# Re-timing of the attention phase's instruction schedule: projection/PV filler per query tile, transpose spacing, FP4 unpack/save steps, and the GpSimd order of zeroing and decoding

A Trainium2 kernel in raw Bass, reviewed for correctness before it was run.

## The reference

~~~python
import numpy as np
import jax
import jax.numpy as jnp
def _softmax(x, axis=-1):
    return jax.nn.softmax(x, axis=axis)
def _gelu(x):
    return jax.nn.gelu(x, approximate=True)
def _silu(x):
    return jax.nn.silu(x)
def _sigmoid(x):
    return jax.nn.sigmoid(x)
def _layernorm(x, axis=-1, eps=1e-05):
    m = jnp.mean(x, axis=axis, keepdims=True)
    v = jnp.var(x, axis=axis, keepdims=True)
    return (x - m) / jnp.sqrt(v + eps)
def _scatter_add(tgt, idx, src, axis=0):
    return tgt.at[idx].add(src)
def _segment_sum(src, seg, n):
    return jax.ops.segment_sum(src, seg, n)
kernel_name = 'mk_adaln_d1_jaxref_r4_4c21b2'
def setup_inputs(seed: int=0):
    np.random.seed(seed)
    _w = jnp.asarray
    def _L0_attn_setup():
        import jax, jax.numpy as jnp
        import numpy as np
        key = jax.random.key(seed)
        ks = jax.random.split(key, 5)
        B, S, D = (1, 1024, 512)
        H, Dh = (16, 128)
        scale = 1.0 / np.sqrt(D).astype(np.float32)
        return {'x': jax.random.normal(ks[0], (B, S, D), dtype=jnp.float32), 'W_K': jax.random.normal(ks[1], (H, Dh, D), dtype=jnp.float32) * scale, 'W_Q': jax.random.normal(ks[2], (H, Dh, D), dtype=jnp.float32) * scale, 'W_V': jax.random.normal(ks[3], (H, Dh, D), dtype=jnp.float32) * scale, 'W_O': jax.random.normal(ks[4], (D, H * Dh), dtype=jnp.float32) * scale}
    _L0_attn_in = _L0_attn_setup()
    def _L0_ffn_setup():
        import jax, jax.numpy as jnp
        import numpy as np
        _FP4_LUT = jnp.array([0.0, 0.5, 1.0, 1.5, 2.0, 3.0, 4.0, 6.0, -0.0, -0.5, -1.0, -1.5, -2.0, -3.0, -4.0, -6.0], dtype=jnp.float32)
        GROUP_SIZE = 128
        EPS = 1e-06
        def _dequant_fp4(packed_i32, scales_f16, group_size):
            out_f, in_p = packed_i32.shape
            w = packed_i32.astype(jnp.uint32)
            shifts = jnp.arange(8, dtype=jnp.uint32) * 4
            nib = w[:, :, None] >> shifts & jnp.uint32(15)
            vals = _FP4_LUT[nib.astype(jnp.int32)].reshape(out_f, in_p * 8)
            s = scales_f16.astype(jnp.float32).T
            s_full = jnp.repeat(s, group_size, axis=1)
            return vals * s_full
        key = jax.random.key(seed)
        k1, k2, k3, k4, k5 = jax.random.split(key, 5)
        B, S, H, I = (4, 512, 512, 1408)
        x = jax.random.normal(k1, (B, S, H), dtype=jnp.float32)
        gate_up_packed = jax.random.randint(k2, (2 * I, H // 8), 0, 2147483647, dtype=jnp.int32)
        gate_up_scales = jax.random.uniform(k3, (H // GROUP_SIZE, 2 * I), dtype=jnp.float32).astype(jnp.float16)
        down_packed = jax.random.randint(k4, (H, I // 8), 0, 2147483647, dtype=jnp.int32)
        down_scales = jax.random.uniform(k5, (I // GROUP_SIZE, H), dtype=jnp.float32).astype(jnp.float16)
        return {'x': x, 'gate_up_packed': gate_up_packed, 'gate_up_scales': gate_up_scales, 'down_packed': down_packed, 'down_scales': down_scales}
    _L0_ffn_in = _L0_ffn_setup()
    _L0_c = _w((lambda *s: np.random.randn(*s).astype(np.float32) * 0.05)(1, 512))
    _L0_wmod = _w((lambda *s: np.random.randn(*s).astype(np.float32) * 0.05)(512, 6 * 512) * 512 ** (-0.5))
    _d = {'L0_attn_x': _L0_attn_in['x'], 'L0_attn_W_K': _L0_attn_in['W_K'], 'L0_attn_W_Q': _L0_attn_in['W_Q'], 'L0_attn_W_V': _L0_attn_in['W_V'], 'L0_attn_W_O': _L0_attn_in['W_O'], 'L0_ffn_gate_up_packed': _L0_ffn_in['gate_up_packed'], 'L0_ffn_gate_up_scales': _L0_ffn_in['gate_up_scales'], 'L0_ffn_down_packed': _L0_ffn_in['down_packed'], 'L0_ffn_down_scales': _L0_ffn_in['down_scales'], 'L0_c': _L0_c, 'L0_wmod': _L0_wmod}
    _x0 = _d['L0_attn_x']
    _d['L0_attn_x'] = jax.random.normal(jax.random.fold_in(jax.random.key(seed), 1), (1, 2048, 512), dtype=_x0.dtype)
    del _x0
    return _d
def reference(L0_attn_x, L0_attn_W_K, L0_attn_W_Q, L0_attn_W_V, L0_attn_W_O, L0_ffn_gate_up_packed, L0_ffn_gate_up_scales, L0_ffn_down_packed, L0_ffn_down_scales, L0_c, L0_wmod):
    def _L0_attn_ref(x, W_K, W_Q, W_V, W_O):
        import jax, jax.numpy as jnp
        import numpy as np
        b, pos, d_model = x.shape
        d_head = W_K.shape[1]
        k = jnp.einsum('ihd,bpd->biph', W_K, x)
        q = jnp.einsum('ihd,bpd->biph', W_Q, x)
        v = jnp.einsum('ihd,bpd->biph', W_V, x)
        scores = jnp.einsum('biph,biqh->biqp', k, q)
        mask = jnp.tril(jnp.ones((pos, pos), dtype=x.dtype))
        masked = scores * mask - jnp.float32(10000000000.0) * (1.0 - mask)
        attn = jax.nn.softmax(masked / jnp.sqrt(jnp.float32(d_head)), axis=-1)
        z = jnp.einsum('biqp,biph->biqh', attn, v)
        z_flat = jnp.transpose(z, (0, 2, 1, 3)).reshape(b, pos, -1)
        out = jnp.einsum('df,bqf->bqd', W_O, z_flat)
        return out
    def _L0_ffn_ref(x, gate_up_packed, gate_up_scales, down_packed, down_scales):
        import jax, jax.numpy as jnp
        import numpy as np
        _FP4_LUT = jnp.array([0.0, 0.5, 1.0, 1.5, 2.0, 3.0, 4.0, 6.0, -0.0, -0.5, -1.0, -1.5, -2.0, -3.0, -4.0, -6.0], dtype=jnp.float32)
        GROUP_SIZE = 128
        EPS = 1e-06
        def _dequant_fp4(packed_i32, scales_f16, group_size):
            out_f, in_p = packed_i32.shape
            w = packed_i32.astype(jnp.uint32)
            shifts = jnp.arange(8, dtype=jnp.uint32) * 4
            nib = w[:, :, None] >> shifts & jnp.uint32(15)
            vals = _FP4_LUT[nib.astype(jnp.int32)].reshape(out_f, in_p * 8)
            s = scales_f16.astype(jnp.float32).T
            s_full = jnp.repeat(s, group_size, axis=1)
            return vals * s_full
        I = gate_up_packed.shape[0] // 2
        w_gu = _dequant_fp4(gate_up_packed, gate_up_scales, GROUP_SIZE)
        w_down = _dequant_fp4(down_packed, down_scales, GROUP_SIZE)
        gate_up = jnp.einsum('bsh,oh->bso', x, w_gu)
        gate, up = (gate_up[..., :I], gate_up[..., I:])
        h = jax.nn.silu(gate) * up
        y = jnp.einsum('bsi,hi->bsh', h, w_down)
        rms = jnp.sqrt(jnp.mean(y * y, axis=-1, keepdims=True) + EPS)
        return y / rms
    x = L0_attn_x
    mod = (_silu(L0_c) @ L0_wmod).reshape(L0_c.shape[0], 6, 1, -1)
    sa, ca, ga, sb, cb, gb = (mod[:, 0], mod[:, 1], mod[:, 2], mod[:, 3], mod[:, 4], mod[:, 5])
    ga = (2 * (ga >= 0) - 1) * jnp.maximum(jnp.abs(ga), 0.25)
    gb = (2 * (gb >= 0) - 1) * jnp.maximum(jnp.abs(gb), 0.25)
    h = _layernorm(x, axis=-1) * (1 + ca) + sa
    x = x + ga * _L0_attn_ref(h, L0_attn_W_K, L0_attn_W_Q, L0_attn_W_V, L0_attn_W_O)
    h = _layernorm(x, axis=-1) * (1 + cb) + sb
    x = x + gb * _L0_ffn_ref(h, L0_ffn_gate_up_packed, L0_ffn_gate_up_scales, L0_ffn_down_packed, L0_ffn_down_scales)
    return x
_drawn_inputs = setup_inputs
def setup_inputs(seed=0):
    import zlib
    import numpy as np
    out = dict(_drawn_inputs(seed))
    spreads = {}
    factors = {}
    for name, (base, spread) in spreads.items():
        noise = np.random.default_rng([zlib.crc32(name.encode()), seed]).standard_normal(out[name].shape)
        drawn = base * np.exp(spread * noise) if base else spread * noise
        out[name] = jnp.asarray(drawn.astype(out[name].dtype))
    for name, factor in factors.items():
        out[name] = (out[name] * factor).astype(out[name].dtype)
    return out
~~~

## The kernel before

This version passed the check below.

Parts that the change does not touch are left out, as marked.

~~~python
from contextlib import ExitStack
from typing import NamedTuple
import concourse.bass as bass
from concourse import mybir
F32 = mybir.dt.float32
F32R = mybir.dt.float32r
BF16 = mybir.dt.bfloat16
F16 = mybir.dt.float16
I32 = mybir.dt.int32
ALU = mybir.AluOpType
ACT = mybir.ActivationFunctionType
AX_X = mybir.AxisListType.X
P = 128
S, D = 2048, 512
H, DH = 16, 128
INTER = 1408
DC = D // P
NT = S // P
BT = 512
NB = S // BT
TPB = BT // P
NI = INTER // P
NPAIR = NT // 2
WO_EARLY = 10
WORDS = P // 8
LN_EPS, RMS_EPS = 1e-5, 1e-6
SOFT = DH ** -0.5
MASKED = 1e10 * SOFT
def n_chunks(i):
    return i // TPB + 1
def chunks_before(i):
    return sum(n_chunks(j) for j in range(i))
CHUNKS = chunks_before(NT)
MULTI = sum(n_chunks(i) for i in range(NT) if n_chunks(i) > 1)
def unit(kind, b):
    return [("P", kind, b, c) for c in range(1 if kind == "VT" else DC)]
def pair(b, lo, hi):
    return [("Z", b, k) for k in range(lo, hi, 2)]
FILL = [
    pair(6, 8, 14) + unit("V", 0),
    pair(7, 0, 4) + unit("VT", 0) + pair(7, 4, 8) + unit("K", 1)[:2],
    unit("K", 1)[2:] + pair(7, 8, 14) + unit("Q", 1)[:2],
    unit("Q", 1)[2:] + pair(7, 14, 16) + pair(0, 0, 2),
    unit("V", 1),
    unit("VT", 1) + pair(1, 0, 4) + unit("K", 2)[:2],
    unit("K", 2)[2:],
    unit("Q", 2) + pair(2, 0, 4),
    pair(2, 4, 6) + unit("V", 2),
    unit("VT", 2) + pair(3, 0, 8),
    unit("K", 3),
    unit("Q", 3) + pair(4, 0, 6),
    pair(4, 6, 10) + unit("V", 3),
    unit("VT", 3) + pair(5, 0, 8),
    pair(5, 8, 12) + unit("Qnext", 0),
    unit("Knext", 0) + pair(6, 0, 8),
]
T_AFTER = (0, 1, 2, 4)
def body(i):
    tile = (i - 1) % NT
    transposes = [(T_AFTER[u], ("T", tile, u)) for u in range(n_chunks(tile))]
    ops = []
    for n, op in enumerate(FILL[i] + [None]):
        while transposes and (transposes[0][0] <= n or op is None):
            ops.append(transposes.pop(0)[1])
        if op:
            ops.append(op)
    return ops
BODY = [body(i) for i in range(NT)]
def of_previous(i, op):
    return (op[0] == "T" and op[1] == NT - 1) or (op[0] == "Z" and op[1] >= NPAIR - 2 and i < 4)
def of_next(op):
    return op[0] == "P" and op[1].endswith("next")
def pieces(i, first, last):
    return [(op, of_previous(i, op)) for op in BODY[i]
            if not (first and of_previous(i, op)) and not (last and of_next(op))]
TAIL = [op for i in range(4) for op in BODY[i] if of_previous(i, op)]
def ends(op):
    if op[0] == "P":
        return op[1] == "VT" or op[3] == DC - 1
    return op[0] == "Z" and op[2] == 2 * op[1]
UNITS = [op[1:3] for ops in BODY for op in ops if op[0] == "P" and ends(op)]
UNIT_AT = {u: n for n, u in enumerate(UNITS)}
SPLIT_UNITS = [u for u in UNITS if u[0] != "V"]
SPLIT_AT = {u: n for n, u in enumerate(SPLIT_UNITS)}
NU, NSU = len(UNITS), len(SPLIT_UNITS)
PREU = 2
MATS = ("Q", "K", "V")
SPLIT_ORDER = ("K", "Q", "V")
UNPACK_STEP = {2: 0, 7: 1, 12: 2}
EXP_AFTER = 1
PIECES = 3
class Tile(NamedTuple):
    t: object
    parity: int
    k: object
    def before(self):
        return Tile(self.t - 1, 1 - self.parity, self.k if self.parity else self.k - 1)
    def after(self):
        return Tile(self.t + 1, 1 - self.parity, self.k + self.parity)
def token_tiles(eng, step):
    for t in range(3):
        step(Tile(t, t % 2, t // 2), t == 0, False)
    with eng.Fori(1, NT // 2 - 1) as u:
        step(Tile(u * 2 + 1, 1, u), False, False)
        step(Tile(u * 2 + 2, 0, u + 1), False, False)
    step(Tile(NT - 1, 1, NT // 2 - 1), False, True)
def rows_of(t):
    return bass.ds(t * P, P)
FIRST, LAST = Tile(0, 0, 0), Tile(NT - 1, 1, NT // 2 - 1)
def is_first(tile):
    return isinstance(tile.t, int) and tile.t == 0
def split_matmul(nc, dst, stat, mov, start, stop):
    nc.tensor.matmul(dst, stat[0], mov[0], start=start, stop=False)
    nc.tensor.matmul(dst, stat[0], mov[1], start=False, stop=False)
    return nc.tensor.matmul(dst, stat[1], mov[0], start=False, stop=stop)
def wait_for(eng, sem, value):
    if not isinstance(value, int) or value > 0:
        eng.wait_ge(sem, value)
def adaln_kernel(nc, x, w_qkv, w_o, gu_packed, gu_scales, dn_packed, dn_scales, c_cols, w_mod, out):
    with ExitStack() as whole:
        hbm = {}
        for name, shape in (("zT", [H, P, S]), ("recips", [H, NPAIR, 2 * P]),
                            ("wgu", [NI, P, DC * 2 * P]), ("wdn", [NI, P, D]), ("x1", [NT, P, D])):
            hbm[name] = nc.dram_tensor("scratch_" + name, shape, F32).ap()
        def sb(name, shape, dt, ctx=whole):
            return ctx.enter_context(nc.sbuf_tensor(name, shape, dt))
        ident = sb("ident", [P, P], F32)
        ident_bf = sb("ident_bf", [P, P], BF16)
        gate_a = sb("gate_a", [P, D], F32)
        gate_b = sb("gate_b", [P, D], F32)
        shift_a = sb("shift_a", [P, DC], F32)
        scale_a = sb("scale_a", [P, DC], F32)
        shift_b = sb("shift_b", [P, DC], F32)
        scale_b = sb("scale_b", [P, DC], F32)
        nib_shift = sb("nib_shift", [P, 1], I32)
        with ExitStack() as first:
            hT_hi, hT_lo = [sb(f"hT_{n}", [P, DC, S], F32R, first) for n in ("hi", "lo")]
            with ExitStack() as ph:
                prologue(nc, ph, x, c_cols, w_mod, ident, ident_bf, gate_a, gate_b, shift_a, scale_a,
                         shift_b, scale_b, nib_shift, hT_hi, hT_lo)
            with ExitStack() as ph:
                attention(nc, ph, hbm, w_qkv, w_o, gu_packed, gu_scales, dn_packed, dn_scales, ident,
                          ident_bf, nib_shift, hT_hi, hT_lo)
            hT2 = [whole.enter_context(nc.sbuf_tensor(f"hT2_{n}", [P, DC, S], F32R, side="right"))
                   for n in ("hi", "lo")]
            with ExitStack() as ph:
                output_projection(nc, ph, hbm, x, w_o, ident, gate_a, shift_b, scale_b, hT_hi, hT_lo, hT2)
        mid = sb("mid", [P, NI, S], F32)
        with ExitStack() as ph:
            gate_up(nc, ph, hbm, mid, hT2)
        with ExitStack() as ph:
            down(nc, ph, hbm, mid, gate_b, hT2, out)
def prologue(nc, ph, x, c_cols, w_mod, ident, ident_bf, gate_a, gate_b, shift_a, scale_a, shift_b,
             scale_b, nib_shift, hT_hi, hT_lo):
    def sb(name, shape, dt):
        return ph.enter_context(nc.sbuf_tensor(name, shape, dt))
    def sem(name):
        return ph.enter_context(nc.semaphore(name))
    SECTIONS = 6
    xt = sb("p_x", [P, NB, TPB, D], F32)
    wm = sb("p_wmod", [P, 3, DC, D], F32)
    c_in = sb("p_c", [P, DC], F32)
    c_silu = sb("p_csilu", [P, DC], F32)
    c_wide = sb("p_cwide", [P, DC, P], F32)
    ones = sb("p_ones", [P, P], F32)
    rows = sb("p_rows", [P, 2, D], F32)
    absr = sb("p_absr", [P, 2, D], F32)
    stats = sb("p_stats", [P, NT, 6], F32)
    mv = sb("p_mv", [P, NT, 2], F32)
    vare = sb("p_vare", [P, NT], F32)
    std = sb("p_std", [P, NT], F32)
    rstd = sb("p_rstd", [P, NT], F32)
    xn = sb("p_xn", [P, TPB, D], F32)
    h32 = sb("p_h32", [P, 2, BT], F32)
    pidx = sb("p_idx", [P, 1], I32)
    ps_mod = ph.enter_context(nc.psum_tensor("p_psmod", [P, 2, D], F32))
    ps_col = ph.enter_context(nc.psum_tensor("p_pscol", [P, 2, D], F32))
    ps_t = ph.enter_context(nc.psum_tensor("p_pst", [P, 4, BT], F32))
    c_loaded = sem("p_c_loaded")
    x_loaded = [sem(f"p_x_loaded{b}") for b in range(NB)]
    wm_loaded = [sem(f"p_wm_loaded{b}") for b in range(SECTIONS)]
    const_zeroed = sem("p_const_zeroed")
    const_ready = sem("p_const_ready")
    c_ready = sem("p_c_ready")
    wide_ready = sem("p_wide_ready")
    mod_ready = sem("p_mod_ready")
    row_ready = sem("p_row_ready")
    col_ready = sem("p_col_ready")
    mod_used = sem("p_mod_used")
    gate_step = sem("p_gate_step")
    dve_step = sem("p_dve_step")
    var_ready = sem("p_var_ready")
    std_ready = sem("p_std_ready")
    xn_ready = sem("p_xn_ready")
    t_ready = sem("p_t_ready")
    h_ready = sem("p_h_ready")
    hi_ready = sem("p_hi_ready")
    lo_ready = sem("p_lo_ready")
    idx_step = sem("p_idx_step")
    cols = {0: shift_a, 1: scale_a, 3: shift_b, 4: scale_b}
    col_number = {s: n for n, s in enumerate(cols)}
    rows_kept = {2: gate_a, 5: gate_b}
    block = ph.enter_context(nc.Block())
    @block.sync
# ... lines 205 to 319 left out
                dve.wait_ge(hi_ready, n + 1)
                nc.vector.tensor_tensor(hT_lo[:, c, b * BT:(b + 1) * BT], h32[:, n % 2, :],
                                        hT_hi[:, c, b * BT:(b + 1) * BT].bitcast(F32), ALU.subtract) \
                  .then_inc(lo_ready, 1)
        normalise(0)
        use_section(0)
        use_section(1)
        for b in range(1, NB):
            normalise(b)
            split(b - 1)
        split(NB - 1)
        for s in range(2, SECTIONS):
            use_section(s)
    @block.tensor
    def _(pe):
        pe.wait_ge(const_ready, 4)
        pe.wait_ge(wide_ready, DC)
        def mod_section(s):
            if s >= 2:
                pe.wait_ge(mod_used, s - 1)
                if s - 2 in cols:
                    pe.wait_ge(row_ready, col_number[s - 2] + 1)
            pe.wait_ge(wm_loaded[s], 16)
            for c in range(DC):
                last = nc.tensor.matmul(ps_mod[:, s % 2, :], c_wide[:, c, :], wm[:, s % 3, c, :],
                                        start=(c == 0), stop=(c == DC - 1))
            last.then_inc(mod_ready, 1)
        def to_columns(s):
            n = col_number[s]
            pe.wait_ge(row_ready, n + 1)
            if n >= 2:
                pe.wait_ge(mod_used, n - 1)
            for c in range(DC):
                last = nc.tensor.transpose(ps_col[:, n % 2, c * P:(c + 1) * P],
                                           rows[:, n % 2, c * P:(c + 1) * P], ident[:, :])
            last.then_inc(col_ready, 1)
        mod_section(0)
        mod_section(1)
        to_columns(0)
        to_columns(1)
        for b in range(NB):
            pe.wait_ge(xn_ready, (b + 1) * TPB)
            for c in range(DC):
                n = b * DC + c
                if n >= 4:
                    pe.wait_ge(h_ready, n - 3)
                for t in range(TPB):
                    last = nc.tensor.transpose(ps_t[:, n % 4, t * P:(t + 1) * P],
                                               xn[:, t, c * P:(c + 1) * P], ident[:, :])
                last.then_inc(t_ready, 1)
        for s in (2, 3):
            mod_section(s)
        to_columns(3)
        mod_section(4)
        to_columns(4)
        mod_section(5)
def attention(nc, ph, hbm, w_qkv, w_o, gu_packed, gu_scales, dn_packed, dn_scales, ident, ident_bf,
              nib_shift, hT_hi, hT_lo):
    def sb(name, shape, dt):
        return ph.enter_context(nc.sbuf_tensor(name, shape, dt))
    def sem(name):
        return ph.enter_context(nc.semaphore(name))
    ZBUF = 2
    causal = sb("causal", [P, P], BF16)
    zeros = sb("zeros", [P, P], F32)
    w_raw = sb("w_raw", [P, 3, DC * DH], F32)
    w_hi = sb("w_hi", [P, 3, DC * DH], F32R)
    w_lo = sb("w_lo", [P, 3, DC * DH], F32R)
    kT = [sb(f"kT_{n}", [P, S], F32R) for n in ("hi", "lo")]
    qT = [sb(f"qT_{n}", [P, 2, BT], F32R) for n in ("hi", "lo")]
    v = [sb(f"v_{n}", [P, NT, DH], F32R) for n in ("hi", "lo")]
    vT = sb("vT", [P, BT], F32)
    probs = sb("probs", [P, 2, S], F32)
    pT = [sb(f"pT_{n}", [P, 3, NT * P], F32R) for n in ("hi", "lo")]
    z = sb("z", [P, ZBUF, 2 * P], F32)
    cmin = sb("cmin", [P, NB], F32)
    rmin = sb("rmin", [P, 2], F32)
    sums = sb("sums", [P, NT], F32)
    recips = sb("recips", [P, NT], F32)
    scales = sb("scales", [P, 2, 2 * P], F32)
    words = sb("words", [P, D], I32)
    code = sb("code", [P, D], I32)
    deq_a = sb("deq_a", [P, D], F32)
    deq_b = sb("deq_b", [P, D], F32)
    qscale = sb("qscale", [P, D], F16)
    halves = sb("halves", [P, 1], F32)
    ps_s = ph.enter_context(nc.psum_tensor("ps_s", [P, NB, BT], F32))
    ps_t = ph.enter_context(nc.psum_tensor("ps_t", [P, 2, BT], F32))
    ps_z = ph.enter_context(nc.psum_tensor("ps_z", [P, 512], F32))
    ps_p = ph.enter_context(nc.psum_tensor("ps_p", [P, BT], F32))
    w_loaded = sem("w_loaded")
    w_split = sem("w_split")
    consts = sem("consts")
    scores_ready = sem("scores_ready")
    chunk_min = sem("chunk_min")
    min_ready = sem("min_ready")
    exp_ready = sem("exp_ready")
    t_ready = sem("t_ready")
    t_hi = sem("t_hi")
    t_lo = sem("t_lo")
    proj_ready = sem("proj_ready")
    proj_hi = sem("proj_hi")
    proj_lo = sem("proj_lo")
    zero_ready = sem("zero_ready")
    z_ready = sem("z_ready")
    z_scaled = sem("z_scaled")
    recip_ready = sem("recip_ready")
    recip_saved = sem("recip_saved")
    scales_loaded = [sem(f"scales_loaded{n}") for n in range(2)]
    z_saved = [sem(f"z_saved{n}") for n in range(ZBUF)]
    words_loaded = sem("words_loaded")
    qscale_loaded = sem("qscale_loaded")
    unpacked = sem("unpacked")
    deq_step = sem("deq_step")
    deq_saved = sem("deq_saved")
    SAVE_AFTER = (0, 3, 5)
    Z_DMAS = (1, 2)
    DEQ_OPS = 9
    LOADS = {0: 2, 1: 2, 2: 1}
    LOADS_BEFORE = {0: 0, 1: 2, 2: 4}
    LOADS_ALL = 5
    wo = [part[:, :, :].rearrange("p c (a n) -> p (c a) n", n=D) for part in (hT_hi, hT_lo)]
    wo_loaded = [sem(f"wo_loaded{n}") for n in range(3)]
    wo_split = sem("wo_split")
    hT_used = PREU + NU * (H - 1) + UNIT_AT[("V", NB - 1)] + 1
    block = ph.enter_context(nc.Block())
    stretches = [(1, NI), (NI, H - 1)]
    @block.sync
    def _(sp):
        sp.dma_start(w_raw[:, :, :], w_qkv[0]).then_inc(w_loaded, 16)
        def load_piece(h, k):
            sp.wait_ge(deq_step, DEQ_OPS * (PIECES * h + k)) if not (isinstance(h, int) and h + k == 0) else None
            if k < 2:
                for c in range(2):
                    src = gu_packed[bass.ds(h, 1), 2 * k + c, :, :]
                    sp.dma_start(words[:, c * 2 * P:(c + 1) * 2 * P],
                                 replicate(src, 2 * P)).then_inc(words_loaded, 16)
                sp.dma_start(qscale[:, :], gu_scales[bass.ds(h, 1), k, :].to_broadcast([P, D])) \
                  .then_inc(qscale_loaded, 16)
            else:
                sp.dma_start(words[:, :], replicate(dn_packed[bass.ds(h, 1), :, :], D)).then_inc(words_loaded, 16)
                sp.dma_start(qscale[:, :], dn_scales[bass.ds(h, 1), :].to_broadcast([P, D])) \
                  .then_inc(qscale_loaded, 16)
        def replicate(src, n):
            a = src.rearrange("a w n -> (a w) n")
            return a.unsqueeze(1).to_broadcast([WORDS, 8, n])
        def save_piece(h, k):
            sp.wait_ge(deq_step, DEQ_OPS * (PIECES * h + k + 1))
            if k < 2:
                dst = hbm["wgu"][bass.ds(h, 1), :, k * D:(k + 1) * D].rearrange("a p n -> (a p) n")
            else:
                dst = hbm["wdn"][bass.ds(h, 1), :, :].rearrange("a p n -> (a p) n")
            sp.dma_start(dst, deq_a[:, :]).then_inc(deq_saved, 16)
        def save_z(h, b):
            sp.wait_ge(z_scaled, NPAIR * h + b + 1)
            dst = hbm["zT"][bass.ds(h, 1), :, b * 2 * P:(b + 1) * 2 * P].rearrange("a p n -> (a p) n")
            n = b % ZBUF
            if b % 2 == 0:
                sp.dma_start(dst, z[:, n, :]).then_inc(z_saved[n], 16)
            else:
                sp.dma_start(dst[:, P:2 * P], z[:, n, 0:P]).then_inc(z_saved[n], 16)
                sp.dma_start(dst[:, 0:P], z[:, n, P:2 * P]).then_inc(z_saved[n], 16)
        def spread_recips(h, b):
            count = NPAIR * h + b
            row = hbm["recips"][bass.ds(h, 1), b, :]
            sp.wait_ge(recip_ready, count + 1)
            sp.dma_start(row.rearrange("a (t p) -> p (a t)", p=P), recips[:, 2 * b:2 * b + 2],
                         allow_slow_non_contiguous=True).then_inc(recip_saved, 16)
            sp.wait_ge(recip_saved, 16 * (count + 1))
            sp.dma_start(scales[:, b % 2, :], row.to_broadcast([P, 2 * P])).then_inc(scales_loaded[b % 2], 16)
        def load_wo(n):
            sp.dma_start(w_raw[:, n % 3, :], w_o[:, n, :]).then_inc(wo_loaded[n % 3], 16)
        def head(h, decode, first, last):
            if last:
                sp.wait_ge(w_split, 6 * H)
                for n in range(3):
                    load_wo(n)
            if not last:
                sp.wait_ge(w_split, 6 * (h + 1))
                sp.dma_start(w_raw[:, :, :], w_qkv[bass.ds(h + 1, 1), :, :, :].rearrange("a p m n -> (a p) m n")) \
                  .then_inc(w_loaded, 16)
            if decode:
                load_piece(h, 0)
            if not first:
                save_z(h - 1, NPAIR - 2)
                spread_recips(h - 1, NPAIR - 1)
            spread_recips(h, 0)
            if not first:
                save_z(h - 1, NPAIR - 1)
            for b in range(NPAIR - 2):
                save_z(h, b)
                spread_recips(h, b + 1)
                if decode and b in SAVE_AFTER:
                    k = SAVE_AFTER.index(b)
                    save_piece(h, k)
                    if k < PIECES - 1:
                        load_piece(h, k + 1)
        head(0, True, True, False)
        for n, (a, z_) in enumerate(stretches):
            with sp.Fori(a, z_) as h:
                head(h, n == 0, False, False)
        head(H - 1, False, False, True)
        for n in range(3, WO_EARLY):
            sp.wait_ge(wo_split, 2 * (n - 2))
            load_wo(n)
        save_z(H - 1, NPAIR - 2)
        spread_recips(H - 1, NPAIR - 1)
        save_z(H - 1, NPAIR - 1)
        for n in range(ZBUF):
            sp.wait_ge(z_saved[n], Z_DMAS[n % 2] * 16 * H * NPAIR // ZBUF)
        sp.wait_ge(deq_saved, 16 * PIECES * NI)
    @block.gpsimd
    def _(pool):
        nc.gpsimd.memset(zeros[:, :], 0.0).then_inc(consts, 1)
        nc.gpsimd.memset(halves[:, :], 0.5).then_inc(consts, 1)
        pool.wait_ge(consts, 2)
        nc.gpsimd.affine_select(out=causal[:, :], in_=zeros[:, :], compare_op=ALU.is_ge, fill=MASKED, base=0,
                                pattern=[[-1, P]], channel_multiplier=1).then_inc(consts, 1)
        def split_weights(h, m, n):
            if n == 0:
                pool.wait_ge(w_loaded, 16 * (h + 1))
            if not (isinstance(h, int) and h == 0):
                pool.wait_ge(proj_ready, PREU + NU * (h - 1) + UNIT_AT[(MATS[m], NB - 1)] + 1)
            nc.gpsimd.tensor_tensor(w_hi[:, m, :], w_raw[:, m, :], zeros[:, 0:1].to_broadcast([P, DC * DH]), ALU.add) \
              .then_inc(w_split, 1)
            pool.wait_ge(w_split, 6 * h + 2 * n + 1)
            nc.gpsimd.tensor_tensor(w_lo[:, m, :], w_raw[:, m, :], w_hi[:, m, :].bitcast(F32), ALU.subtract) \
              .then_inc(w_split, 1)
        def zero_block(h, b):
            if not (isinstance(h, int) and NPAIR * h + b < 2):
                pool.wait_ge(z_ready, NPAIR * h + b - 1)
            for part in pT:
                nc.gpsimd.tensor_tensor(part[:, 2 * (b % 2), (2 * b + 1) * P:(2 * b + 2) * P],
                                        zeros[:, :], zeros[:, :], ALU.add).then_inc(zero_ready, 1)
        def decode_piece(h, k):
            base = PIECES * h + k
            made = DEQ_OPS * base
            halves_wide = halves[:, 0:1].to_broadcast([P, D])
            code_f, sign_f = code[:, :].bitcast(F32), words[:, :].bitcast(F32)
            pool.wait_ge(unpacked, 3 * (base + 1))
            pool.wait_ge(qscale_loaded, 16 * (base + 1))
            wait_for(pool, deq_saved, 16 * base)
            wait_for(pool, deq_step, made)
            nc.gpsimd.tensor_tensor(deq_b[:, :], qscale[:, :], halves_wide, ALU.mult).then_inc(deq_step, 1)
            nc.gpsimd.tensor_scalar(sign_f, words[:, :], -0.25, 1.0, ALU.mult, ALU.add).then_inc(deq_step, 1)
            nc.gpsimd.tensor_scalar(deq_a[:, :], code[:, :], 4.0, -16.0, ALU.max, ALU.add).then_inc(deq_step, 1)
            pool.wait_ge(deq_step, made + 3)
            nc.gpsimd.tensor_tensor(sign_f, sign_f, deq_b[:, :], ALU.mult).then_inc(deq_step, 1)
            nc.gpsimd.tensor_scalar(code_f, code[:, :], 1.0, None, ALU.mult).then_inc(deq_step, 1)
            pool.wait_ge(deq_step, made + 5)
            nc.gpsimd.tensor_tensor(deq_a[:, :], deq_a[:, :], code_f, ALU.add).then_inc(deq_step, 1)
            nc.gpsimd.tensor_scalar(deq_b[:, :], code_f, 6.0, 2.0, ALU.max, ALU.mult).then_inc(deq_step, 1)
            pool.wait_ge(deq_step, made + 7)
            nc.gpsimd.tensor_tensor(deq_a[:, :], deq_a[:, :], deq_b[:, :], ALU.add).then_inc(deq_step, 1)
            pool.wait_ge(deq_step, made + 8)
            nc.gpsimd.tensor_tensor(deq_a[:, :], deq_a[:, :], sign_f, ALU.mult).then_inc(deq_step, 1)
        def split_wo(n):
            pool.wait_ge(wo_loaded[n % 3], 16 * (n // 3 + 1))
            pool.wait_ge(proj_ready, hT_used)
            nc.gpsimd.tensor_tensor(wo[0][:, n, :], w_raw[:, n % 3, :], zeros[:, 0:1].to_broadcast([P, D]), ALU.add) \
              .then_inc(wo_split, 1)
            pool.wait_ge(wo_split, 2 * n + 1)
            nc.gpsimd.tensor_tensor(wo[1][:, n, :], w_raw[:, n % 3, :], wo[0][:, n, :].bitcast(F32), ALU.subtract) \
              .then_inc(wo_split, 1)
        def head(h, decode, last):
            zero_block(h, 0)
            if decode:
                decode_piece(h, 0)
            for b in range(1, 4):
                zero_block(h, b)
            if decode:
                decode_piece(h, 1)
            zero_block(h, 4)
            if not last:
                split_weights(h + 1, MATS.index("K"), 0)
            zero_block(h, 5)
            if not last:
                split_weights(h + 1, MATS.index("Q"), 1)
            zero_block(h, 6)
            if last:
                for n in range(2):
                    split_wo(n)
            if not last:
                split_weights(h + 1, MATS.index("V"), 2)
            if decode:
                decode_piece(h, 2)
            zero_block(h, 7)
            if last:
                for n in range(2, WO_EARLY):
                    split_wo(n)
        for n, m in enumerate(SPLIT_ORDER):
            split_weights(0, MATS.index(m), n)
        head(0, True, False)
        for n, (a, z_) in enumerate(stretches):
            with pool.Fori(a, z_) as h:
                head(h, n == 0, False)
        head(H - 1, False, True)
    @block.tensor
    def _(pe):
        def project(h, kind, b, c):
            unit = (kind, b)
            if c:
                pass
            elif h is None:
                nth = {"Q": 0, "K": 1}[kind]
                if nth:
                    pe.wait_ge(proj_lo, nth)
            else:
                nth = UNIT_AT[unit]
                prev = UNITS[nth - 1] if nth else None
                if prev and prev[0] == "V":
                    pe.wait_ge(proj_hi, PREU + NU * h + nth)
                else:
                    pe.wait_ge(proj_lo, PREU + NSU * h + (SPLIT_AT[prev] + 1 if prev else 0))
            if kind == "VT":
                if prev[0] != "V":
                    pe.wait_ge(proj_hi, PREU + NU * h + UNIT_AT[("V", b)] + 1)
                for t in range(TPB):
                    last = nc.tensor.transpose(ps_p[:, t * P:(t + 1) * P], vT[:, t * P:(t + 1) * P], ident[:, :])
            else:
                m = MATS.index(kind[0])
                if c:
                    pass
                elif h is None:
                    pe.wait_ge(w_split, 2 * SPLIT_ORDER.index(kind) + 2)
                elif b == 0:
                    pe.wait_ge(w_split, 6 * (h if kind == "V" else h + 1) + 2 * SPLIT_ORDER.index(kind[0]) + 2)
                w = [part[:, m, c * DH:(c + 1) * DH] for part in (w_hi, w_lo)]
                ht = [part[:, c, b * BT:(b + 1) * BT] for part in (hT_hi, hT_lo)]
                last = split_matmul(nc, ps_p[:, :], w, ht, c == 0, c == DC - 1)
            if kind == "VT" or c == DC - 1:
                last.then_inc(proj_ready, 1)
        def lo_count(h, unit):
            if unit[0] in ("Q", "K") and unit[1] == 0:
                return PREU + NSU * h
            return PREU + NSU * h + SPLIT_AT[unit] + 1
        def made_at(unit):
            return SPLIT_AT[unit] if unit in SPLIT_AT else -1
        def scores(h, i):
            pe.wait_ge(exp_ready, NT * h + i) if not (isinstance(h, int) and h + i == 0) else None
            b, r = divmod(i, TPB)
            if r == 0:
                pe.wait_ge(proj_lo, lo_count(h, max((("Q", b), ("K", b)), key=made_at)))
            q = [part[:, b % 2, r * P:(r + 1) * P] for part in qT]
            for c in range(b + 1):
                n = BT if c < b else max(r + 1, 2) * P
                k = [part[:, c * BT:c * BT + n] for part in kT]
                diagonal = c == b
                last = split_matmul(nc, ps_s[:, c, 0:n], q, k, True, True)
                if diagonal:
                    last = nc.tensor.matmul(ps_s[:, c, r * P:(r + 1) * P], ident_bf[:, :], causal[:, :],
                                            start=False, stop=True, skip_group_check=True)
                last.then_inc(scores_ready, 1)
        def transposes(h, i, u):
            if u == 0:
                pe.wait_ge(exp_ready, NT * h + i + 1)
            n = chunks_before(i) + u
            if not (isinstance(h, int) and CHUNKS * h + n < 2):
                pe.wait_ge(t_lo, CHUNKS * h + n - 1)
            for k in range(4 * u, min(4 * u + 4, i + 1)):
                last = nc.tensor.transpose(ps_t[:, n % 2, (k - 4 * u) * P:(k - 4 * u + 1) * P],
                                           probs[:, i % 2, k * P:(k + 1) * P], ident[:, :])
            last.then_inc(t_ready, 1)
        def pv(h, b, k0):
            if k0 == 0:
                if not (isinstance(h, int) and h + b == 0):
                    pe.wait_ge(z_scaled, NPAIR * h + b)
                pe.wait_ge(zero_ready, 2 * (NPAIR * h + b + 1))
            if k0 % 4 == 0:
                pe.wait_ge(t_lo, CHUNKS * h + chunks_before(2 * b + 1) + k0 // 4 + 1)
                pe.wait_ge(proj_lo, lo_count(h, ("VT", k0 // 4)))
            a = b % 2
            for k in (k0, k0 + 1):
                p = [part[:, a:a + 2, k * P:(k + 1) * P] for part in pT]
                vv = [part[:, k, :] for part in v]
                last = split_matmul(nc, ps_z[:, 0:2 * P], vv, p, k == 0, k == 2 * b + 1)
            if k == 2 * b + 1:
                last.then_inc(z_ready, 1)
        def run(h, op):
            {"T": transposes, "P": project, "Z": pv}[op[0]](h, *op[1:])
        def head(h, first, last):
            for i in range(NT):
                scores(h, i)
                for op, previous in pieces(i, first, last):
                    run(h - 1 if previous else h, op)
        pe.wait_ge(consts, 3)
        for kind in ("Q", "K"):
            for c in range(DC):
# ... lines 708 to 716 left out
    def _(act):
        def unit_hi(h, unit):
            kind, b = unit
            if h is None:
                nth = {"Q": 0, "K": 1}[kind]
                act.wait_ge(proj_ready, nth + 1)
            else:
                act.wait_ge(proj_ready, PREU + NU * h + UNIT_AT[unit] + 1)
            if kind == "V":
                ins = nc.scalar.activation(vT[:, :], ps_p[:, :], ACT.Copy)
            elif kind == "VT":
                ins = nc.scalar.activation(v[0][:, b * TPB:(b + 1) * TPB, :],
                                           ps_p[:, :].rearrange("p (t n) -> p t n", t=TPB), ACT.Copy)
# ... lines 730 to 768 left out
    def _(dve):
        def unit_lo(h, unit):
            kind, b = unit
            if kind == "V":
                return
# ... lines 774 to 776 left out
            else:
                dve.wait_ge(proj_hi, PREU + NU * h + UNIT_AT[unit] + 1)
            if kind == "VT":
                parts = [part[:, b * TPB:(b + 1) * TPB, :].rearrange("p t n -> p (t n)") for part in v]
            elif kind[0] == "Q":
# ... lines 782 to 835 left out
        def head(h, decode, first, last):
            for i in range(NT):
# ... lines 838 to 840 left out
                for op, previous in pieces(i, first, last):
                    finish(h - 1 if previous else h, op)
                if decode and i in UNPACK_STEP:
                    unpack(h, UNPACK_STEP[i])
        unit_lo(None, ("Q", 0))
        unit_lo(None, ("K", 0))
# ... lines 847 to 854 left out
def output_projection(nc, ph, hbm, x, w_o, ident, gate_a, shift_b, scale_b, hT_hi, hT_lo, hT):
    def sb(name, shape, dt):
        return ph.enter_context(nc.sbuf_tensor(name, shape, dt))
    def sem(name):
        return ph.enter_context(nc.semaphore("o_" + name))
    HH = H // 2
    RW = 2
    WO_STAGES = (H - WO_EARLY) // RW
# ... lines 863 to 876 left out
    ps_o = ph.enter_context(nc.psum_tensor("o_pso", [P, 2, 512], F32))
    ps_t = ph.enter_context(nc.psum_tensor("o_pst", [P, 2, 512], F32))
# ... lines 879 to 897 left out
    STEPS = 4
# ... lines 899 to 1058 left out
def gate_up(nc, ph, hbm, mid, hT):
    def sb(name, shape, dt):
        return ph.enter_context(nc.sbuf_tensor(name, shape, dt))
    def sem(name):
        return ph.enter_context(nc.semaphore("g_" + name))
# ... lines 1064 to 1066 left out
    ps = [ph.enter_context(nc.psum_tensor(f"g_ps{m}", [P, NB, BT], F32)) for m in ("gate", "up")]
# ... lines 1068 to 1142 left out
def down(nc, ph, hbm, mid, gate_b, hT, out):
    def sb(name, shape, dt):
        return ph.enter_context(nc.sbuf_tensor(name, shape, dt))
    def sem(name):
        return ph.enter_context(nc.semaphore("d_" + name))
# ... lines 1148 to 1157 left out
    ps_y = ph.enter_context(nc.psum_tensor("d_psy", [P, 2, 512], F32))
# ... lines 1159 to 1171 left out
    STEPS = 2
# ... lines 1173 to 1254 left out
def kernel(L0_attn_x, L0_attn_W_K, L0_attn_W_Q, L0_attn_W_V, L0_attn_W_O, L0_ffn_gate_up_packed,
# ... lines 1256 to 1279 left out
    for n, v in arrays.items():
        ins[n] = nc.dram_tensor("in_" + n, v.shape, mybir.dt.from_np(v.dtype), kind="ExternalInput").ap()
    out = nc.dram_tensor("out_x", [S, D], F32, kind="ExternalOutput").ap()
# ... lines 1283 to 1286 left out
~~~

## The change

The attention loop interleaves projections, probability transposes and P·V matmuls behind the scores of each query tile. The change rebalances that filler: projection units are split less across steps, PV pairs 0, 2 and 7 move to other steps, and the transposes of a tile are spaced further apart. The FP4 unpack steps, the matching saves and the GpSimd decode pieces shift with them, so that zero blocks are ready earlier and the side work falls where engines have slack.

~~~diff
--- before.py
+++ after.py
@@ -38,24 +38,24 @@
     return [("Z", b, k) for k in range(lo, hi, 2)]
 FILL = [
     pair(6, 8, 14) + unit("V", 0),
     pair(7, 0, 4) + unit("VT", 0) + pair(7, 4, 8) + unit("K", 1)[:2],
-    unit("K", 1)[2:] + pair(7, 8, 14) + unit("Q", 1)[:2],
-    unit("Q", 1)[2:] + pair(7, 14, 16) + pair(0, 0, 2),
-    unit("V", 1),
-    unit("VT", 1) + pair(1, 0, 4) + unit("K", 2)[:2],
-    unit("K", 2)[2:],
-    unit("Q", 2) + pair(2, 0, 4),
-    pair(2, 4, 6) + unit("V", 2),
+    unit("K", 1)[2:] + pair(7, 8, 12) + unit("Q", 1)[:3],
+    unit("Q", 1)[3:] + pair(7, 12, 16),
+    pair(0, 0, 2) + unit("V", 1),
+    unit("VT", 1) + pair(1, 0, 4),
+    unit("K", 2),
+    unit("Q", 2) + pair(2, 0, 6),
+    unit("V", 2),
     unit("VT", 2) + pair(3, 0, 8),
     unit("K", 3),
     unit("Q", 3) + pair(4, 0, 6),
     pair(4, 6, 10) + unit("V", 3),
     unit("VT", 3) + pair(5, 0, 8),
     pair(5, 8, 12) + unit("Qnext", 0),
     unit("Knext", 0) + pair(6, 0, 8),
 ]
-T_AFTER = (0, 1, 2, 4)
+T_AFTER = (0, 2, 3, 5)
 def body(i):
     tile = (i - 1) % NT
     transposes = [(T_AFTER[u], ("T", tile, u)) for u in range(n_chunks(tile))]
     ops = []
@@ -85,9 +85,9 @@
 NU, NSU = len(UNITS), len(SPLIT_UNITS)
 PREU = 2
 MATS = ("Q", "K", "V")
 SPLIT_ORDER = ("K", "Q", "V")
-UNPACK_STEP = {2: 0, 7: 1, 12: 2}
+UNPACK_STEP = {3: 0, 7: 1, 13: 2}
 EXP_AFTER = 1
 PIECES = 3
 class Tile(NamedTuple):
     t: object
@@ -431,9 +431,9 @@
     qscale_loaded = sem("qscale_loaded")
     unpacked = sem("unpacked")
     deq_step = sem("deq_step")
     deq_saved = sem("deq_saved")
-    SAVE_AFTER = (0, 3, 5)
+    SAVE_AFTER = (1, 4, 5)
     Z_DMAS = (1, 2)
     DEQ_OPS = 9
     LOADS = {0: 2, 1: 2, 2: 1}
     LOADS_BEFORE = {0: 0, 1: 2, 2: 4}
@@ -581,16 +581,16 @@
             pool.wait_ge(wo_split, 2 * n + 1)
             nc.gpsimd.tensor_tensor(wo[1][:, n, :], w_raw[:, n % 3, :], wo[0][:, n, :].bitcast(F32), ALU.subtract) \
               .then_inc(wo_split, 1)
         def head(h, decode, last):
-            zero_block(h, 0)
+            for b in range(3):
+                zero_block(h, b)
             if decode:
                 decode_piece(h, 0)
-            for b in range(1, 4):
-                zero_block(h, b)
+            zero_block(h, 3)
+            zero_block(h, 4)
             if decode:
                 decode_piece(h, 1)
-            zero_block(h, 4)
             if not last:
                 split_weights(h + 1, MATS.index("K"), 0)
             zero_block(h, 5)
             if not last:
~~~

## The check

The check is the build for the chip, then a run in the instruction-level simulator with its race detector on. The run must end, and the outputs must be finite and agree with the reference within bounds. The ways it can end:

A. it passes
B. a data race: two accesses to the same memory (SBUF, PSUM or DRAM) that nothing orders, a PSUM bank conflict among them
C. a semaphore race: a wait that different increments can meet, or an increment or clear that is not ordered with a wait and can change what the wait sees
D. deadlock or hang: instructions wait on each other for ever, whether the build finds the cycle, the simulator stops, or the run times out
E. NaN or inf turns up in an output or on the way
F. wrong values: finite, but they differ from the reference by more than the check allows
G. a read of memory that was never written or still holds another tile's data, or an access out of bounds
H. the build refuses the kernel: no space, an operand or instruction that the hardware rules do not allow, or a check of the builder such as low-precision accumulation
I. the chip stops the program with an error

## The review, before the run

**Order of units.** `UNITS` is derived from `BODY`. It still reads V0, VT0, K1, Q1, V1, VT1, K2, Q2, V2, VT2, K3, Q3, V3, VT3, Qnext, Knext. So `UNIT_AT`, `SPLIT_AT` and every `proj_*` count are unchanged. Q1 and K1 finish before `scores(4)`, and Q2 and K2 before `scores(8)`. `of_previous` still catches pair 7, whose last ops are in body 3 (`i < 4`).

**v reuse.** VT0 overwrites v tiles 0..3 after the previous head's Z7.0 and Z7.2. Body 1 keeps that order, and PE program order through `proj_ready` provides the ordering.

**GpSimd order.**
- `zero_block(2)` needs Z0 (body 4), `zero_block(3)` needs Z1 (body 5), and `zero_block(4)` needs Z2 (body 7).
- Z2, Z3 and Z4 need those blocks in bodies 7, 9 and 11.
- `decode_piece(h,0)` needs the unpack after body 3, and piece 1 the unpack after body 7.
- The K split needs K3 (body 10) and is wanted at body 14. No cycle is found.

**SP order.**
- Piece 1 is loaded after `save_z(h,1)` and `spread_recips(h,2)`, before the unpack of body 7.
- Piece 2 is loaded after `save_z(h,4)` (Z4 ends in body 12) and `spread_recips(h,5)`, before the unpack of body 13.
- Z2 now ends in body 7. That is the same 2b+3 distance as Z1 and Z3, so the reciprocal should be ready.
- The waits on `deq_step` and `deq_saved` keep their counts.

**pT slots (least trusted).** `pT` has three slots. `a = b % 2` with `part[:, a:a + 2, ...]` gives slots 0,1 to even pairs and 1,2 to odd pairs. `zero_block` uses slot `2 * (b % 2)` for the even tile, and `save_z` swaps halves for odd pairs. So every odd tile 2b+1 lives in slot 1. A chunk of tile 2b+1 can therefore overwrite columns that Z(b-1) reads.

No semaphore counts single PV steps: `z_ready` rises only at the end of a pair. In the old body 0 the order was T15.0, Z6.8, T15.1, Z6.10, T15.2, Z6.12. T15.2 waits for `t_lo` of T15.0. Had the ACT or DVE copy of T15.0 waited for all of Z6, that version would have deadlocked. So slot 1 must be protected by PE order: Z(b-1) on those columns comes first, then the transpose, then `t_ready`, then the copy. The Trainium skill's PSUM page says matmuls complete in program order, so this is sound when the order holds.

Checking the new bodies against that rule:
- T1.0 (body 2) comes after Z7.0 (body 1): safe.
- T5 comes after Z1 (body 5), T7 after Z2 (body 7), and T9 after Z3 (body 9): safe.
- T11.1 and T11.2 come after Z4.6 and Z4.8. T13.2 comes after Z5.10. T15.2 and T15.3 come after Z6.12: safe, also in `TAIL`.
- T3.0 is in body 4. `FILL[4]` is now `pair(0, 0, 2) + unit("V", 1)`, and `T_AFTER[0]` is 0, so PE issues `scores(4)`, T3.0, Z0.0, V1. Before, Z0.0 closed body 3, ahead of T3.0.

T3.0 transposes k = 0..3, and its copies fill slot 1, columns 0..511, in both hi and lo. Z0.0 reads slots 0 and 1, columns 0..255, where slot 1 must still hold tile 1. The `t_ready` increment for T3.0 stands before Z0.0 in PE program order. Z0.0's waits (`z_scaled` for 8h, `zero_ready`, `t_lo` of tile 1, `proj_lo` of VT0) all refer to earlier work. Nothing shown keeps ACT's hi copy or DVE's lo subtraction behind Z0.0's matmuls, and this recurs in every head. If the copy lands first, tile 1's PV uses tile 3's probabilities.

The one open point is that the ACT and DVE copy code is not shown. A special `z_ready` wait there would save it, but the old schedule makes a general one impossible.

Slots 0 and 2 are safe: T4 follows Z0, T6 follows Z1, and T2 follows Z7.2. `probs`, `qT`, `kT`, `z` and `scales` keep their orderings.

Chances: A 0.12, B 0.75, C 0.01, D 0.04, E 0.01, F 0.05, G 0.01, H 0.01, I 0.00.

Forecast: B

## The result

The version failed with a data race.

~~~text
RaceCondition: Single-core race (core 0)
WRITE(pT_hi) without proper synchronization with prior op READ(pT_hi) which is PE instruction #204, but this WRITE is only synchronized with PE instructions through #201.
Prior Instruction I-1663 :  PE Matmult out=[dt.float32@ps_z_set:[[512, 128], [1, 256]]] in=[dt.float32r@pT_hi_set:[[6144, 128], [2048, 2], [1, 128]], dt.float32r@v_lo_set:[[2048, 128], [1, 128]]] start_tensor_calc=False stop_tensor_calc=False tile_size=(128, 128) tile_position=(0, 0) 
Current Instruction I-5203 : ACT Activation wait:S[t_ready]>=4 out=[dt.float32r@pT_hi_set+2048:[[6144, 128], [1, 512]]] in=[dt.float32@ps_t_set+512:[[1024, 128], [1, 512]], 0, 1, 0] func=ActivationFunctionType.Copy  update:S[t_hi]++1
~~~

## The repair

A later version passed the same check. Against the failing version:

~~~diff
--- before.py
+++ after.py
@@ -51,19 +51,23 @@
     unit("Q", 3) + pair(4, 0, 6),
     pair(4, 6, 10) + unit("V", 3),
     unit("VT", 3) + pair(5, 0, 8),
     pair(5, 8, 12) + unit("Qnext", 0),
     unit("Knext", 0) + pair(6, 0, 8),
 ]
 T_AFTER = (0, 2, 3, 5)
 def body(i):
     tile = (i - 1) % NT
-    transposes = [(T_AFTER[u], ("T", tile, u)) for u in range(n_chunks(tile))]
+    def position(u):
+        readers = [n + 1 for n, op in enumerate(FILL[i])
+                   if op[0] == "Z" and tile == (2 * op[1] + 3) % NT and op[2] // 4 <= u]
+        return max([T_AFTER[u]] + readers)
+    transposes = [(position(u), ("T", tile, u)) for u in range(n_chunks(tile))]
     ops = []
     for n, op in enumerate(FILL[i] + [None]):
         while transposes and (transposes[0][0] <= n or op is None):
             ops.append(transposes.pop(0)[1])
         if op:
             ops.append(op)
     return ops
 BODY = [body(i) for i in range(NT)]
 def of_previous(i, op):
~~~

## Why

**The fault.** In the failing version `FILL[3]` ends with `pair(7, 12, 16)`, and `FILL[4]` is `pair(0, 0, 2) + unit("V", 1)`. Before the change, `pair(0, 0, 2)` was the last item of `FILL[3]`. The first entry of `T_AFTER` is 0 in both versions, so `body(4)` emits the transpose of tile 3, chunk 0 (T3.0) before any filler. The PE order in step 4 is therefore `scores(4)`, T3.0, Z0.0, V1.

**Why the two collide.** `pv(h, 0, 0)` has `a = b % 2` equal to 0, so `part[:, a:a + 2, k * P:(k + 1) * P]` reads slots 0 and 1 of `pT`. Slot 1 must still hold tile 1. Tile 3 also lives in slot 1, and its chunk 0 covers columns 0..511.

**Reading the message.**
- The writer waits for `t_ready>=4`. Tiles 0, 1 and 2 have one chunk each, and the first head drops the previous head's transposes. The fourth increment is T3.0, with n = 3.
- Its source is `ps_t_set+512`, which is bank n % 2 = 1. Its destination is `pT_hi_set+2048`, 512 wide, which is slot 1, columns 0..511.
- The reader takes `pT_hi_set` from offset 0 with `[2048, 2], [1, 128]`, which is slots 0 and 1 at k = 0. Its other operand is `v_lo_set` from offset 0. That is the third matmul of `split_matmul` for k = 0 of Z0.0.
- `last.then_inc(t_ready, 1)` sits on T3.0's last transpose. It orders the copy after the PE work up to that transpose and after nothing later. If #201 is that transpose, the three matmuls of k = 0 are #202 to #204. The spacing fits, although the tool's numbering is not explained.

Before the change, Z0.0 stood at the end of step 3, ahead of T3.0. PE order plus `t_ready` then covered the reads. In the failing version nothing else does so: `t_ready` is the only wait the message prints on the copy, and the tool finds the write ordered only through PE #201.

**The repair.** The new `position(u)` collects `readers` with `tile == (2 * op[1] + 3) % NT and op[2] // 4 <= u`, and returns `max([T_AFTER[u]] + readers)`. For i = 4, the tile is 3 and the first filler op is Z0.0, so T3.0 moves from position 0 to position 1. The order becomes Z0.0, T3.0, V1, and `t_ready` now follows the matmuls that read slot 1. This cures the race by restoring the order; it does not silence the check.

Counted over all sixteen bodies, this is the only position that changes. Bodies 0, 12 and 14 also have such readers, but `T_AFTER` already places their transposes late enough. Body 2 has pair 7 for tile 1, but only k0 = 8 and 10, which chunk 0 does not touch.

The edits to `T_AFTER`, `UNPACK_STEP`, `SAVE_AFTER` and the GpSimd order of zero blocks and decodes remain in the version that passed. They have nothing to do with the fault.

**Limits.** The repair looks only at PV ops in the same body and only at odd tiles' slot 1. A Z0.0 moved to a later step would bring the race back (not run).

**Not settled.** The tool names only `pT_hi`. The write to `pT_lo` is in lines left out. The run stopped at the race, so no wrong value was shown.

## On a chip

It can do harm: if ScalarE's copy lands before TensorE has read slot 1, tile 1's P·V product uses tile 3's probabilities, giving wrong finite numbers, and nothing in the kernel shown would report it. This rests on the code and on the Trainium skill's architecture overview, which says engines run in parallel and are ordered only by semaphores. How often the timing loses was not run.

## The review in hindsight

The review was right in letter and in place. The deciding step was to treat slot 1 as guarded by PE order alone: "Z(b-1) on those columns comes first, then the transpose, then `t_ready`, then the copy." It then checked the transposes of the odd tiles in the new bodies against that rule and found that only T3.0 against Z0.0 broke it.

It also dealt with the copy code it could not see. The old step 0 ran T15.2 before Z6.12, and T15.2 waits for the copies of T15.0. A copy that always waited for the end of the pair would have deadlocked there. That argument rules out a general wait on `z_ready`, and the review rightly left a special one open. The tool's message, in which the copy is ordered only through PE #201, closed that point.

The statement that the hi and lo copies both race was confirmed for hi only.

## What to carry to other kernels

When a hand-made schedule moves a reader past another instruction, list every buffer slot whose reuse is guarded only by one engine's program order. On TensorE, whose matmuls complete in program order, a completion semaphore covers the matmuls issued up to the one that carries it, and nothing issued afterwards. For each slot, check that the last reader is issued before the instruction whose semaphore releases the next writer. Where the schedule is generated, derive that position from the readers, as the repair does for the readers in the same step, and check readers in later steps separately.
